# Reordering the attention-to-FFN tail across four engines, with earlier expert-bias and one-hot work on the vector engine

A Trainium2 kernel in raw Bass, reviewed for correctness before it was run.

## The reference

~~~python
import numpy as np
import jax
import jax.numpy as jnp
def _softmax(x, axis=-1):
    return jax.nn.softmax(x, axis=axis)
def _gelu(x):
    return jax.nn.gelu(x, approximate=True)
def _silu(x):
    return jax.nn.silu(x)
def _sigmoid(x):
    return jax.nn.sigmoid(x)
def _layernorm(x, axis=-1, eps=1e-05):
    m = jnp.mean(x, axis=axis, keepdims=True)
    v = jnp.var(x, axis=axis, keepdims=True)
    return (x - m) / jnp.sqrt(v + eps)
def _scatter_add(tgt, idx, src, axis=0):
    return tgt.at[idx].add(src)
def _segment_sum(src, seg, n):
    return jax.ops.segment_sum(src, seg, n)
kernel_name = 'mk_lm_tower_d1_tok_ids512_r4_9d927a'
def setup_inputs(seed: int=0):
    np.random.seed(seed)
    _w = jnp.asarray
    def _rec_inputs():
        import jax
        import jax.numpy as jnp
        _rk = jax.random.key(seed)
        x = jax.random.randint(jax.random.fold_in(_rk, 1), (2, 2048), 0, 64, jnp.int32)
        return x
    x = _rec_inputs()
    def _L0_tok_setup():
        import jax, jax.numpy as jnp
        import numpy as np
        key = jax.random.key(seed)
        k1, k2 = jax.random.split(key)
        N_SYMBOLS, D = (64, 128)
        B, T = (64, 256)
        val = np.sqrt(3.0) * np.sqrt(2.0 / (N_SYMBOLS + D))
        weight = jax.random.uniform(k1, (N_SYMBOLS, D), jnp.float32, -val, val)
        x = jax.random.randint(k2, (B, T), 0, N_SYMBOLS, dtype=jnp.int64)
        end_ids = jnp.arange(2, dtype=jnp.int64)
        return {'weight': weight, 'x': x, 'end_ids': end_ids}
    _L0_tok_all = _L0_tok_setup()
    _L0_tok_in = {k: v for k, v in _L0_tok_all.items() if k in ('weight', 'end_ids')}
    del _L0_tok_all
    def _L0_attn_setup():
        import jax, jax.numpy as jnp
        import numpy as np
        EPS = 1e-05
        def _layernorm(x):
            mu = x.mean(axis=-1, keepdims=True)
            var = x.var(axis=-1, keepdims=True)
            return (x - mu) / jnp.sqrt(var + EPS)
        key = jax.random.key(seed)
        k1, k2, k3, k4, k5 = jax.random.split(key, 5)
        B, T, E, H = (8, 512, 128, 8)
        d = E // H
        return {'input1': jax.random.normal(k1, (B, T, E), dtype=jnp.float32), 'Wq': jax.random.normal(k2, (H, d), dtype=jnp.float32) * 0.1, 'Wk': jax.random.normal(k3, (H, d), dtype=jnp.float32) * 0.1, 'Wv': jax.random.normal(k4, (H, d, d), dtype=jnp.float32) * 0.1, 'Wm': jax.random.normal(k5, (E, E), dtype=jnp.float32) * 0.05}
    _L0_attn_all = _L0_attn_setup()
    _L0_attn_in = {k: v for k, v in _L0_attn_all.items() if k in ('Wq', 'Wk', 'Wv', 'Wm')}
    del _L0_attn_all
    def _L0_ffn_setup():
        import jax, jax.numpy as jnp
        import numpy as np
        D = 128
        E = 8
        K = 2
        EXP = 4
        LN_EPS = 1e-05
        key = jax.random.key(seed)
        ks = jax.random.split(key, 8)
        B, T = (8, 512)
        Dh = D * EXP
        x = jax.random.normal(ks[0], (B, T, D), dtype=jnp.float32)
        ln_g = jnp.ones((D,), dtype=jnp.float32)
        ln_b = jnp.zeros((D,), dtype=jnp.float32)
        lim_r = np.sqrt(6.0 / (D + E)).astype(np.float32)
        w_r = jax.random.uniform(ks[1], (E, D), dtype=jnp.float32, minval=-lim_r, maxval=lim_r)
        b_r = jnp.zeros((E,), dtype=jnp.float32)
        lim1 = np.sqrt(6.0 / (D + Dh)).astype(np.float32)
        W1 = jax.random.uniform(ks[2], (E, D, Dh), dtype=jnp.float32, minval=-lim1, maxval=lim1)
        b1 = jnp.zeros((E, Dh), dtype=jnp.float32)
        W2 = jax.random.uniform(ks[3], (E, Dh, D), dtype=jnp.float32, minval=-lim1, maxval=lim1)
        b2 = jnp.zeros((E, D), dtype=jnp.float32)
        return {'x': x, 'ln_g': ln_g, 'ln_b': ln_b, 'w_r': w_r, 'b_r': b_r, 'W1': W1, 'b1': b1, 'W2': W2, 'b2': b2}
    _L0_ffn_all = _L0_ffn_setup()
    _L0_ffn_in = {k: v for k, v in _L0_ffn_all.items() if k in ('ln_g', 'ln_b', 'w_r', 'b_r', 'W1', 'b1', 'W2', 'b2')}
    del _L0_ffn_all
    return {'x': x, 'L0_tok_weight': _L0_tok_in['weight'], 'L0_tok_end_ids': _L0_tok_in['end_ids'], 'L0_attn_Wq': _L0_attn_in['Wq'], 'L0_attn_Wk': _L0_attn_in['Wk'], 'L0_attn_Wv': _L0_attn_in['Wv'], 'L0_attn_Wm': _L0_attn_in['Wm'], 'L0_ffn_ln_g': _L0_ffn_in['ln_g'], 'L0_ffn_ln_b': _L0_ffn_in['ln_b'], 'L0_ffn_w_r': _L0_ffn_in['w_r'], 'L0_ffn_b_r': _L0_ffn_in['b_r'], 'L0_ffn_W1': _L0_ffn_in['W1'], 'L0_ffn_b1': _L0_ffn_in['b1'], 'L0_ffn_W2': _L0_ffn_in['W2'], 'L0_ffn_b2': _L0_ffn_in['b2']}
def reference(x, L0_tok_weight, L0_tok_end_ids, L0_attn_Wq, L0_attn_Wk, L0_attn_Wv, L0_attn_Wm, L0_ffn_ln_g, L0_ffn_ln_b, L0_ffn_w_r, L0_ffn_b_r, L0_ffn_W1, L0_ffn_b1, L0_ffn_W2, L0_ffn_b2):
    import jax
    import jax.numpy as jnp
    def _L0_tok_ref(weight, x, end_ids):
        import jax, jax.numpy as jnp
        import numpy as np
        emb = weight[x]
        end_vecs = weight[end_ids] * jnp.asarray(1.5, weight.dtype)
        B, T, D = emb.shape
        def step(carry, inp):
            vec, has = carry
            e_t, x_t = inp
            eq = x_t[:, None] == end_ids[None, :]
            is_end = eq.any(axis=1)
            idx = jnp.argmax(eq, axis=1)
            out = e_t + jnp.where((has & ~is_end)[:, None], vec, jnp.zeros((), e_t.dtype))
            new_vec = jnp.where(is_end[:, None], end_vecs[idx], vec)
            new_has = has | is_end
            return ((new_vec, new_has), out)
        init = (jnp.zeros((B, D), emb.dtype), jnp.zeros((B,), dtype=bool))
        _, outs = jax.lax.scan(step, init, (emb.transpose(1, 0, 2), x.T), reverse=True)
        return outs.transpose(1, 0, 2)
    def _L0_attn_ref(input1, Wq, Wk, Wv, Wm):
        import jax, jax.numpy as jnp
        import numpy as np
        EPS = 1e-05
        def _layernorm(x):
            mu = x.mean(axis=-1, keepdims=True)
            var = x.var(axis=-1, keepdims=True)
            return (x - mu) / jnp.sqrt(var + EPS)
        B, T, E = input1.shape
        H, d = Wq.shape
        xn = _layernorm(input1)
        xh = xn.reshape(B, T, H, d)
        Q = jnp.einsum('bthd,hd->bht', xh, Wq)
        K = jnp.einsum('bthd,hd->bht', xh, Wk)
        V = jnp.einsum('bthd,hde->bhte', xh, Wv)
        A = -(Q[:, :, :, None] - K[:, :, None, :]) ** 2
        P = jax.nn.softmax(A / d ** 0.5, axis=-1)
        O = jnp.einsum('bhts,bhse->bhte', P, V)
        head_result = O.transpose(0, 2, 1, 3).reshape(B, T, E)
        return head_result @ Wm + input1
    def _L0_ffn_ref(x, ln_g, ln_b, w_r, b_r, W1, b1, W2, b2):
        import jax, jax.numpy as jnp
        import numpy as np
        D = 128
        E = 8
        K = 2
        EXP = 4
        LN_EPS = 1e-05
        B, T, d = x.shape
        mu = jnp.mean(x, axis=-1, keepdims=True)
        var = jnp.mean(jnp.square(x - mu), axis=-1, keepdims=True)
        h = (x - mu) * jax.lax.rsqrt(var + LN_EPS) * ln_g + ln_b
        logits = jnp.einsum('btd,ed->bte', h, w_r) + b_r
        topk_vals, topk_idx = jax.lax.top_k(logits, K)
        gates = jax.nn.softmax(topk_vals, axis=-1)
        hf = h.reshape(B * T, d)
        hid = jax.nn.gelu(jnp.einsum('nd,edf->nef', hf, W1) + b1, approximate=False)
        expert_stack = jnp.einsum('nef,efd->ned', hid, W2) + b2
        idx_flat = topk_idx.reshape(B * T, K)
        gates_flat = gates.reshape(B * T, K)
        gathered = jnp.take_along_axis(expert_stack, idx_flat[:, :, None], axis=1)
        mixed = jnp.sum(gathered * gates_flat[:, :, None], axis=1).reshape(B, T, d)
        return x + mixed
    h = _L0_tok_ref(L0_tok_weight, x, L0_tok_end_ids)
    h = h + _L0_attn_ref(_layernorm(h, axis=-1), L0_attn_Wq, L0_attn_Wk, L0_attn_Wv, L0_attn_Wm)
    h = h + _L0_ffn_ref(_layernorm(h, axis=-1), L0_ffn_ln_g, L0_ffn_ln_b, L0_ffn_w_r, L0_ffn_b_r, L0_ffn_W1, L0_ffn_b1, L0_ffn_W2, L0_ffn_b2)
    return h
_drawn_inputs = setup_inputs
def setup_inputs(seed=0):
    import zlib
    import numpy as np
    out = dict(_drawn_inputs(seed))
    spreads = {'L0_ffn_ln_g': (1.0, 0.2),
     'L0_ffn_ln_b': (0.0, 0.1),
     'L0_ffn_b_r': (0.0, 0.359),
     'L0_ffn_b1': (0.0, 0.294),
     'L0_ffn_b2': (0.0, 0.1)}
    factors = {'L0_attn_Wq': 5.748, 'L0_attn_Wk': 6.091}
    for name, (base, spread) in spreads.items():
        noise = np.random.default_rng([zlib.crc32(name.encode()), seed]).standard_normal(out[name].shape)
        drawn = base * np.exp(spread * noise) if base else spread * noise
        out[name] = jnp.asarray(drawn.astype(out[name].dtype))
    for name, factor in factors.items():
        out[name] = (out[name] * factor).astype(out[name].dtype)
    return out
~~~

## The kernel before

This version passed the check below.

Parts that the change does not touch are left out, as marked.

~~~python
from contextlib import ExitStack
import numpy as np
import concourse.bass as bass
from concourse import mybir
F32 = mybir.dt.float32
F32R = mybir.dt.float32r
BF16 = mybir.dt.bfloat16
I32 = mybir.dt.int32
ALU = mybir.AluOpType
ACT = mybir.ActivationFunctionType
AX = mybir.AxisListType
P = 128
B, T, D = 2, 2048, 128
SYM = 64
STATES = 3
CLS = STATES * SYM
ROWS = B * CLS
NT = ROWS // P
H, HD = 8, 16
HA = HD + 1
VB = 2 * HA
LOW = 32
KR = LOW + B * H
Q_HI, Q_LO = 2 * LOW, 3 * LOW
E, DH = 8, 512
FT = DH // P
J = T // P
EPS = 1e-5
HALF = 64
PAIRS = H // 2
ABSENT = 1e18
BANK = 512
UNITS = NT * PAIRS
HT = 2 * B
def build(nc, x, weight, end_ids, columns, wv, wm, b_r, w1, ffn_columns, b2, w2, out):
    ctx = ExitStack()
    with ctx:
        def sb(name, shape, dt=F32):
            return ctx.enter_context(nc.sbuf_tensor(name, shape, dt))
        def sem(name):
            return ctx.enter_context(nc.semaphore(name))
        ps = ctx.enter_context(nc.psum_tensor("ps", [P, 8, BANK], F32))
# ... lines 43 to 50 left out
        br_row = sb("br_row", [P, E])
        ffn_cols = sb("ffn_cols", [P, E + E * FT])
        wr_t = ffn_cols[:, 0:E]
        b1_col = ffn_cols[:, E:].rearrange("p (e t) -> p e t", e=E)
        b2_rows = sb("b2_rows", [P, E, D])
        w1_f = sb("w1_f", [P, E, DH])
        w2_f = sb("w2_f", [P, E, FT, D])
        w1_hi = sb("w1_hi", [P, E, DH], F32R)
        w1_lo = sb("w1_lo", [P, E, DH], F32R)
# ... lines 60 to 62 left out
        half_of_row = sb("half_of_row", [P, 2])
        iota_part = sb("iota_part", [P, 1])
        iota_row = sb("iota_row", [P, SYM], BF16)
        iota_code = sb("iota_code", [P, STATES])
# ... lines 67 to 71 left out
        before = sb("before", [P, E, E])
        neg_half = sb("neg_half", [P, NT])
        warm = sb("warm", [P, 1])
        warm2 = sb("warm2", [P, 1])
        x_f = sb("x_f", [P, B, J])
        ends_f = sb("ends_f", [P, 2])
# ... lines 78 to 93 left out
        cls_dram = nc.dram_tensor("cls_dram", [1, B * J * P], BF16).ap()
# ... lines 95 to 112 left out
        count_half = sb("count_half", [P, B * STATES, 2])
        v_cnt = sb("v_cnt", [P, STATES, PAIRS, P])
        base_scale = sb("base_scale", [P, NT])
        base_shift = sb("base_shift", [P, NT])
        prob = sb("prob", [P, PAIRS, STATES, ROWS])
        prob_flat = prob[:].rearrange("p k s q -> p (k s q)")
        hot_sym = (prob_flat[:, 0:SYM * B * J // 2].bitcast(BF16)
# ... lines 120 to 122 left out
        cls_all = sb("cls_all", [P, B * J, P], BF16)
        rden = sb("rden", [P, NT, PAIRS, 2])
        heads = sb("heads", [P, NT, PAIRS, 2, HD])
        heads_t = sb("heads_t", [P, NT, P])
        h1 = sb("h1", [P, NT, D])
        stats3 = sb("stats3", [P, NT, 6])
        mv3 = sb("mv3", [P, NT, 2])
        var3 = sb("var3", [P, NT, 2])
        rstd3 = sb("rstd3", [P, NT, 2])
        hn = sb("hn", [P, NT, D])
        hn_t = sb("hn_t", [P, ROWS])
# ... lines 134 to 146 left out
        tab = sb("tab", [P, NT, 2, D], F32R)
        hid = prob_flat[:, 0:2 * FT * ROWS].rearrange("p (k t r) -> p k t r", k=2, t=FT)
        y = w1_f[:].rearrange("p e (j d) -> p (e j) d", d=D).rearrange("p (b j) d -> p b j d", b=B)
        x_in = sem("x_in")
# ... lines 151 to 170 left out
        rstd_ready = sem("rstd_ready")
        var3_ready = sem("var3_ready")
        rstd3_ready = sem("rstd3_ready")
        xn_ready = sem("xn_ready")
        xf_ready = sem("xf_ready")
# ... lines 176 to 227 left out
        hnt_ready = sem("hnt_ready")
        hn_split = sem("hn_split")
        logit_done = sem("logit_done")
        logit_read = sem("logit_read")
# ... lines 232 to 250 left out
        BK_QUERY, BK_KEY, BK_CLS = 4, 3, 2
        DIRECT_BANKS = (0, 1)
        TURNED_BANKS = (2, 4, 5)
        NEAR_BANKS = (3, 2, 1)
        O_BANKS = (7, 6)
        CHAIN_BANKS = (3, 0, 3)
        ROUTE_BANKS = (4, 5, 4)
        FIRST_BANKS = (1, 2, 6)
        FIRST_DOWN = (7, 5, 4)
        TILE_COLS = (slice(0, P), slice(P, 2 * P), slice(HALF, HALF + P))
        HOT_RUN = J // 2
        HOT_STEPS = HT * J // HOT_RUN
        Y_GROUPS = B * J // 2
        OUTPUTS = [(0, 1), (1, 1)] + [(g, 2) for g in range(2, Y_GROUPS - 2, 2)] + [(Y_GROUPS - 2, 1), (Y_GROUPS - 1, 1)]
        SMALL = 3
        def heads_parts(i):
            return (1, 3, 4)[i]
        def tile(i):
            return slice(i * P, (i + 1) * P)
        def att_bank(i):
            return CHAIN_BANKS[i]
        def down_bank(e, i):
            return FIRST_DOWN[i] if e == 0 else 4 + ((e - 1) * NT + i) % 4
        def weigh_step(e, i):
            return NT + 2 * NT * e + (NT if e == E - 1 else 0) + i + 1
        def bias_step(e, i):
            return NT + 2 * NT * e + (0 if e == E - 1 else NT) + i + 1
        def direct_bank(n):
            return ps[:, DIRECT_BANKS[n % 2], 0:CLS * 2]
        def turned_bank(n):
            return ps[:, TURNED_BANKS[n % 3], 0:ROWS]
        block = ctx.enter_context(nc.Block())
        @block.sync
        def _(sp):
            sp.dma_start(x_i[:], x.rearrange("b (p j) -> p b j", p=P)).then_inc(x_in, 16)
            sp.dma_start(emb[:], weight).then_inc(emb_in, 16)
            sp.dma_start(wv_rows[:], wv).then_inc(wv_in, 16)
            for i in range(4):
                sp.dma_start(w1_f[:, 2 * i:2 * i + 2, :],
                             w1[2 * i:2 * i + 2].rearrange("e d f -> d e f")).then_inc(w1_in[i], 16)
            for i in range(4):
                for e in (2 * i, 2 * i + 1):
                    sp.dma_start(w2_f[:, e], w2[e].rearrange("(t f) d -> f t d", f=P)).then_inc(w2_in[i], 16)
            sp.dma_start(b2_rows[:].rearrange("p e d -> p (e d)"), b2.to_broadcast([P, E * D])).then_inc(b2_in, 16)
            sp.wait_ge(clsrow_ready, 1)
            sp.dma_start(cls_dram.rearrange("o (k p) -> (o k) p", p=P), cls_row[:]).then_inc(clsdram_out, 16)
            sp.wait_ge(clsdram_out, 16)
# ... lines 298 to 306 left out
        def _(pool):
# ... lines 308 to 312 left out
            def settle():
                pool.wait_ge(pool_step, n)
            G = nc.gpsimd
            step(G.memset(ident[:], 0.0))
# ... lines 317 to 320 left out
            G.affine_select(out=ident[:], in_=ident[:], compare_op=ALU.not_equal, fill=1.0,
                            base=0, pattern=[[-1, P]], channel_multiplier=1).then_inc(ident_ready, 1)
            G.iota(iota_part[:], pattern=[[0, 1]], base=0, channel_multiplier=1,
                   allow_small_or_imprecise_dtypes=True).then_inc(ident_ready, 1)
            G.iota(iota_row[:], pattern=[[1, SYM]], base=0, channel_multiplier=0,
# ... lines 326 to 331 left out
            G.iota(iota_code[:], pattern=[[1, STATES]], base=0, channel_multiplier=0,
                   allow_small_or_imprecise_dtypes=True).then_inc(iota_ready, 1)
            step(G.memset(neg_half[:], -0.5))
            step(G.memset(batch_sel[:, 0], 1.0))
            step(G.memset(batch_sel[:, 1], 0.0))
# ... lines 337 to 347 left out
                                 base=STATES - 1, pattern=[[0, 1]], channel_multiplier=-1))
            step(G.affine_select(out=own_batch[:, 1:2], in_=own_batch[:, 1:2], compare_op=ALU.is_ge, fill=0.0,
                                 base=-STATES, pattern=[[0, 1]], channel_multiplier=1))
            for b in range(B):
                step(G.affine_select(out=state_absent[:], in_=state_absent[:], compare_op=ALU.not_equal,
                                     fill=ABSENT, base=-STATES * b, pattern=[[-1, STATES]],
                                     channel_multiplier=1))
                settle()
            G.affine_select(out=before[:], in_=before[:], compare_op=ALU.is_gt, fill=0.0, base=0,
                            pattern=[[1, E], [-1, E]], channel_multiplier=0).then_inc(select_ready, 1)
            step(G.memset(keys_hl[:].bitcast(F32), 0.0))
            settle()
            G.memset(keys_hl[Q_HI:Q_HI + H].bitcast(F32), -1.0).then_inc(key_zero, 1)
            G.memset(keys_hl[Q_LO:Q_LO + H].bitcast(F32), -1.0).then_inc(key_zero, 1)
            pool.wait_ge(key_zero, 2)
            pool.wait_ge(var_ready, 1)
            G.tensor_tensor(rstd[:, 1, 0:2], var[:, 1, 0:2], neg_half[:, 0:2], ALU.pow).then_inc(rstd_ready, 1)
            def low_w1(e):
                pool.wait_ge(w1_hi_ready, e)
                G.tensor_tensor(w1_lo[:, e], w1_f[:, e], w1_hi[:, e].bitcast(F32), ALU.subtract).then_inc(w1_lo_ready, 1)
            def roots(i):
                for k in (1, 0):
                    pool.wait_ge(var3_ready, 2 * i + 2 - k)
                    G.tensor_tensor(rstd3[:, i, k:k + 1], var3[:, i, k:k + 1], neg_half[:, 0:1],
                                    ALU.pow).then_inc(rstd3_ready, 1)
            pool.wait_ge(var_ready, 2)
            G.tensor_tensor(rstd[:, 0], var[:, 0], neg_half[:], ALU.pow).then_inc(rstd_ready, 1)
            def weigh_counts():
                pool.wait_ge(values_copied, 2)
                pool.wait_ge(row_masks, 2)
                step(G.tensor_tensor(count_half[:], count[:].unsqueeze(2)
                                     .to_broadcast([P, B * STATES, 2]), half_of_row[:].unsqueeze(1)
                                     .to_broadcast([P, B * STATES, 2]), ALU.mult))
                settle()
                pool.wait_ge(value_zero, 1)
                for b in range(B):
                    G.tensor_copy(v_cnt[:, :, :, b * VB:(b + 1) * VB].rearrange("p s k (m e) -> p s k m e", m=2)[..., HD],
                                  count_half[:, b * STATES:(b + 1) * STATES].unsqueeze(2)
                                  .to_broadcast([P, STATES, PAIRS, 2])).then_inc(v_ready, 1)
            def weigh_values(b):
                heads_of = [P, PAIRS, 2, HD]
                for st in range(STATES):
                    G.tensor_tensor(v_cnt[:, st, :, b * VB:(b + 1) * VB].rearrange("p k (m e) -> p k m e", m=2)[..., 0:HD],
                                    v_rows[:, st * D:(st + 1) * D].rearrange("p (k m e) -> p k m e", k=PAIRS, m=2),
                                    count_half[:, b * STATES + st].unsqueeze(1).unsqueeze(3).to_broadcast(heads_of),
                                    ALU.mult).then_inc(v_ready, 1)
            weigh_counts()
            weigh_values(0)
            weigh_values(1)
            pool.wait_ge(base_coef, 1)
            for i in range(NT):
                G.tensor_scalar(u_h0[:, i], h0[:, i], base_scale[:, i:i + 1], base_shift[:, i:i + 1], ALU.mult,
                                ALU.add).then_inc(u_ready, 1)
            pool.wait_ge(side_ready, PAIRS - 1)
            pool.wait_ge(last_side, 2)
            for e in range(1, 6):
                low_w1(e)
            for i in range(NT):
                roots(i)
            for e in range(6, E):
                low_w1(e)
        @block.scalar
        def _(act):
            act.dma_start(ends_i[:], end_ids.to_broadcast([P, 2])).then_inc(end_in, 16)
            act.dma_start(cols[:], columns).then_inc(cols_in, 16)
            for dst, src in ((wm_sb[:], wm), (br_row[:], b_r.to_broadcast([P, E])), (ffn_cols[:], ffn_columns)):
                act.dma_start(dst, src).then_inc(small_in, 16)
            act.wait_ge(ident_ready, 2)
            nc.scalar.activation(warm[:], iota_part[:], ACT.Exp, scale=-1.0)
            act.wait_ge(query_zero, 1)
            act.wait_ge(row_masks, 1)
            nc.scalar.activation(query_side[0:KR].rearrange("p (b q) -> p b q", b=B),
                                 batch_of_row[0:KR].unsqueeze(2).to_broadcast([KR, B, CLS]), ACT.Copy).then_inc(batch_rows, 1)
            nc.scalar.activation(v_cnt[:, :, :, B * VB:P].rearrange("p s k n -> p (s k) n"),
                                 ident[:, 0:P - B * VB].unsqueeze(1).to_broadcast([P, STATES * PAIRS, P - B * VB]),
                                 ACT.Copy, scale=0.0).then_inc(value_zero, 1)
            for n, (a, z) in enumerate(((0, 2), (2, 3))):
                act.wait_ge(h0_done, n + 1)
                nc.scalar.activation(h0[:, a:z], ps[:, BK_H0, a * D:z * D].rearrange("p (t d) -> p t d", d=D),
# ... lines 427 to 434 left out
            def spread_near(i):
                act.wait_ge(closest_ready, PAIRS * (i + 1))
                nc.scalar.activation(near[:, i], closest[:, i].unsqueeze(2).to_broadcast([P, H, SYM]), ACT.Square,
                                     scale=0.5).then_inc(near_ready, 1)
            def exps(i, k):
                act.wait_ge(shift_ready, i * PAIRS + k + 1)
                p = prob[:, k, :, tile(i)]
                nc.scalar.activation(p, p, ACT.Exp, scale=-1.0).then_inc(prob_ready, 1)
            def turn_heads(i):
                act.wait_ge(headst_done, i + 1)
                nc.scalar.activation(heads_t[:, i], ps[:, att_bank(i), 2 * P:3 * P], ACT.Copy).then_inc(headst_ready, 1)
            def take_residual(i):
                act.wait_ge(mean_read, i + 1)
                nc.scalar.activation(h1[:, i], ps[:, att_bank(i), 3 * P:4 * P], ACT.Copy).then_inc(h1_ready, 1)
            def take_rows(i):
                act.wait_ge(hnt_done, i + 1)
                nc.scalar.activation(hn_t[:, tile(i)], ps[:, ROUTE_BANKS[i], 0:P], ACT.Identity, scale=g_col,
# ... lines 452 to 475 left out
            nc.scalar.activation(v_rows[:], ps[:, BK_QV, 0:STATES * D], ACT.Copy).then_inc(values_copied, 1)
            act.wait_ge(cols_in, 16)
            for n in range(0, 3):
                squares(n)
            spread_near(0)
            for n in range(3, 6):
                squares(n)
            exps(0, 0)
            for n in range(6, 9):
                squares(n)
            exps(0, 1)
            spread_near(1)
            for n in range(9, 12):
                squares(n)
            exps(0, 2)
            spread_near(2)
            exps(0, 3)
            for k in range(PAIRS):
                exps(1, k)
            turn_heads(0)
            exps(2, 0)
            exps(2, 1)
            exps(2, 2)
            take_residual(0)
            exps(2, 3)
            nc.scalar.activation(warm2[:], iota_part[:], ACT.Gelu)
            act.wait_ge(small_in, 16 * SMALL)
            def first_gelu(i, f):
                act.wait_ge(first_done, i + 1)
                nc.scalar.activation(hid[:, 0, f, tile(i)], ps[:, FIRST_BANKS[i], f * P:(f + 1) * P], ACT.Gelu,
                                     bias=b1_col[:, 0, f:f + 1]).then_inc(first_ready, 1)
            take_rows(0)
            turn_heads(1)
            turn_heads(2)
            take_residual(1)
            first_gelu(0, 0)
            take_rows(1)
            first_gelu(0, 1)
            take_residual(2)
            first_gelu(0, 2)
            first_gelu(0, 3)
            first_gelu(1, 0)
            take_rows(2)
            for f in range(1, FT):
                first_gelu(1, f)
            for f in range(FT):
                first_gelu(2, f)
            for e in range(1, E):
                for f in range(FT):
                    n = (e - 1) * FT + f
                    if n == 1:
                        act.wait_ge(gap_ready, 1)
                        nc.scalar.activation(pair_tanh[:], pair_gap[:], ACT.Tanh).then_inc(tanh_ready, 1)
                    act.wait_ge(up_done, n + 1)
                    if e >= 2:
                        act.wait_ge(down_done, NT * (e - 1))
                    nc.scalar.activation(hid[:, e % 2, f], ps[:, f, 0:ROWS], ACT.Gelu,
                                         bias=b1_col[:, e, f:f + 1]).then_inc(gelu_ready, 1)
            for g in range(Y_GROUPS):
                act.wait_ge(y_done, g + 1)
                nc.scalar.activation(y[:, g * 2 // J, g * 2 % J:g * 2 % J + 2],
                                     ps[:, g % 8, :].rearrange("p (j k d) -> p j k d", j=2, k=2)[:, :, 0],
                                     ACT.Copy).then_inc(y_hi, 1)
        @block.vector
        def _(dve):
# ... lines 541 to 547 left out
            V = nc.vector
# ... lines 549 to 571 left out
            for s, k in ((1, 1), (2, 0)):
                step(V.tensor_scalar(end_hot[:, s:s + 1], iota_part[0:SYM], ends_f[0:SYM, k:k + 1], 1.5,
                                     ALU.is_equal, ALU.mult))
            settle()
# ... lines 576 to 656 left out
            V.tensor_tensor(query_side[Q_LO:Q_LO + H].rearrange("p (b q) -> p b q", b=B),
                            ps[Q_LO:Q_LO + H, BK_QUERY, 0:CLS].unsqueeze(1).to_broadcast([H, B, CLS]),
                            query_side[Q_LO:Q_LO + H].bitcast(F32).rearrange("p (b q) -> p b q", b=B),
                            ALU.subtract).then_inc(query_split, 1)
            def residual_coefficients():
                dve.wait_ge(rstd_ready, 2)
                step(V.tensor_scalar(base_scale[:], rstd[:, 0], 1.0, None, ALU.add))
# ... lines 664 to 678 left out
            def closest_keys(i, k):
                n = i * PAIRS + k
                dve.wait_ge(direct_done, n + 1)
                V.tensor_reduce(closest[:, i, 2 * k:2 * k + 2],
                                direct_bank(n).rearrange("p (s m c) -> p m s c", s=STATES, m=2), AX.XY, ALU.min,
                                apply_absolute_value=True).then_inc(closest_ready, 1)
            def shift(i, k):
                dve.wait_ge(square_ready, STATES * (k + 1))
                dve.wait_ge(neart_done, i + 1)
# ... lines 688 to 690 left out
            def class_ids():
                for t, a, z, own, first in ((0, 0, P, 1, 0), (1, 0, HALF, 1, P), (1, HALF, P, 0, -1), (2, 0, HALF, 0, -1),
                                            (2, HALF, P, 1, -HALF), (3, 0, P, 1, HALF)):
                    step(V.tensor_scalar(hot_id[a:z, t:t + 1], iota_part[a:z], float(own), float(first), ALU.mult,
                                         ALU.add))
            def normalise_heads(i):
                dve.wait_ge(o_done, PAIRS * (i + 1))
                o = (ps[:, O_BANKS[i % 2]].rearrange("p (k n) -> p k n", k=PAIRS)[:, :, 0:B * VB]
                     .rearrange("p k (b m e) -> p b k m e", b=B, m=2))
                rows = ((0, P, i // 2),) if i != 1 else ((0, HALF, 0), (HALF, P, 1))
                for a, z, b in rows:
                    step(V.reciprocal(rden[a:z, i], o[a:z, b, :, :, HD]))
                settle()
                for a, z, b in rows:
                    V.tensor_tensor(heads[a:z, i], o[a:z, b, :, :, 0:HD], rden[a:z, i].unsqueeze(3)
                                    .to_broadcast([z - a, PAIRS, 2, HD]), ALU.mult).then_inc(heads_ready, 1)
            def residual(i):
                dve.wait_ge(att_done, i + 1)
                V.bn_stats(stats3[:, i], ps[:, att_bank(i), 3 * P:4 * P]).then_inc(mean_read, 1)
                dve.wait_ge(mean_read, i + 1)
                step(V.bn_aggr(mv3[:, i], stats3[:, i]))
                settle()
                V.tensor_scalar(var3[:, i, 1:2], mv3[:, i, 1:2], 1.0 + EPS, EPS * EPS, ALU.mult, ALU.add).then_inc(var3_ready, 1)
                V.tensor_scalar(var3[:, i, 0:1], mv3[:, i, 1:2], EPS, None, ALU.add).then_inc(var3_ready, 1)
            def double_norm(i):
                dve.wait_ge(rstd3_ready, 2 * i + 1)
                dve.wait_ge(h1_ready, i + 1)
                V.tensor_scalar(hn[:, i], h1[:, i], mv3[:, i, 0:1], rstd3[:, i, 1:2], ALU.subtract, ALU.mult).then_inc(hn_ready, 1)
            def split_rows(i):
                c = slice(i * P, (i + 1) * P)
                dve.wait_ge(hnt_ready, i + 1)
                V.tensor_copy(hn_hi[:, c], hn_t[:, c]).then_inc(hn_split, 1)
                dve.wait_ge(hn_split, 2 * i + 1)
                V.tensor_tensor(hn_lo[:, c], hn_t[:, c], hn_hi[:, c].bitcast(F32), ALU.subtract).then_inc(hn_split, 1)
            def read_logits(i):
                dve.wait_ge(logit_done, i + 1)
                V.tensor_tensor(logit[:, i], ps[:, ROUTE_BANKS[i], P:P + E], br_row[:], ALU.add).then_inc(logit_read, 1)
            def base_rows(i):
                dve.wait_ge(rstd3_ready, 2 * i + 2)
                step(V.tensor_scalar(acc[:, i], h1[:, i], mv3[:, i, 0:1], rstd3[:, i, 0:1], ALU.subtract, ALU.mult))
                settle()
                V.tensor_tensor(acc[:, i], h1[:, i], acc[:, i], ALU.add).then_inc(acc_step, 1)
            spread_keys(0)
            spread_keys(1)
            spread_keys(2)
            for k in range(PAIRS):
                closest_keys(0, k)
                if k == 0:
                    residual_coefficients()
            closest_keys(1, 0)
            closest_keys(1, 1)
            shift(0, 0)
            closest_keys(1, 2)
            closest_keys(1, 3)
            shift(0, 1)
            closest_keys(2, 0)
            closest_keys(2, 1)
            shift(0, 2)
            closest_keys(2, 2)
            closest_keys(2, 3)
            shift(0, 3)
            shift(1, 0)
            shift(1, 1)
            normalise_heads(0)
            shift(1, 2)
            shift(1, 3)
            shift(2, 0)
            shift(2, 1)
            dve.wait_ge(small_in, 16 * SMALL)
            residual(0)
            shift(2, 2)
            normalise_heads(1)
            shift(2, 3)
            double_norm(0)
            normalise_heads(2)
            residual(1)
            double_norm(1)
            residual(2)
            split_rows(0)
            double_norm(2)
            read_logits(0)
            split_rows(1)
            base_rows(0)
            split_rows(2)
            read_logits(1)
            read_logits(2)
            dve.wait_ge(logit_read, NT)
            pairs = [P, NT, E, E]
            other = logit[:].unsqueeze(2).to_broadcast(pairs)
            own = logit[:].unsqueeze(3).to_broadcast(pairs)
            step(V.tensor_tensor(tie, other, own, ALU.is_equal))
            step(V.tensor_tensor(above[:], other, own, ALU.is_gt))
            settle()
            step(V.tensor_tensor(tie, tie, before[:].unsqueeze(1).to_broadcast(pairs), ALU.mult))
            settle()
            step(V.tensor_tensor(above[:], above[:], tie, ALU.add))
            settle()
            step(V.tensor_reduce(rank[:], above[:], AX.X, ALU.add))
            settle()
            step(V.scalar_tensor_tensor(out=pair_logit[:], in0=rank[:], scalar=2.0, in1=logit[:], op0=ALU.is_lt,
                                        op1=ALU.mult))
            step(V.tensor_scalar(pair_half[:], rank[:], 2.0, 0.5, ALU.is_lt, ALU.mult))
            settle()
            step(V.tensor_reduce(pair_sum[:, :, 0], pair_logit[:], AX.X, ALU.add))
            settle()
# ... lines 796 to 798 left out
            step(V.scalar_tensor_tensor(out=gate[:], in0=pair_tanh[:], scalar=1.0, in1=pair_half[:], op0=ALU.add, op1=ALU.mult))
            def weigh_bias(e, i):
                dve.wait_ge(acc_step, bias_step(e, i) - NT)
                V.scalar_tensor_tensor(out=acc[:, i], in0=b2_rows[:, e], scalar=gate[:, i, e:e + 1], in1=acc[:, i],
                                       op0=ALU.mult, op1=ALU.add).then_inc(acc_step, 1)
            def weigh(e, i):
                dve.wait_ge(down_done, e * NT + i + 1)
                dve.wait_ge(acc_step, weigh_step(e, i) - NT)
                V.scalar_tensor_tensor(out=acc[:, i], in0=ps[:, down_bank(e, i), 0:D], scalar=gate[:, i, e:e + 1],
                                       in1=acc[:, i], op0=ALU.mult, op1=ALU.add).then_inc(acc_step, 1)
            def make_table(i):
                dve.wait_ge(acc_step, weigh_step(E - 1, i))
                V.tensor_copy(tab[:, i, 0], acc[:, i]).then_inc(table_ready, 1)
                dve.wait_ge(table_ready, 2 * i + 1)
                V.tensor_tensor(tab[:, i, 1], acc[:, i], tab[:, i, 0].bitcast(F32), ALU.subtract).then_inc(table_ready, 1)
            def one_hot(g):
                t, j = g // (J // HOT_RUN), g % (J // HOT_RUN) * HOT_RUN
                dve.wait_ge(clsall_in, 16)
                k = t // 2 * J + j
                V.tensor_scalar(hot[:, t, j:j + HOT_RUN], cls_all[:, k:k + HOT_RUN],
                                hot_id[:, t:t + 1], None, ALU.is_equal).then_inc(hot_out, 1)
            base_rows(1)
            base_rows(2)
            class_ids()
            settle()
            dve.wait_ge(b2_in, 16)
            for e in range(E - 1):
                for i in range(NT):
                    weigh(e, i)
                for i in range(NT):
                    weigh_bias(e, i)
                one_hot(e)
            for i in range(NT):
                weigh_bias(E - 1, i)
            one_hot(HOT_STEPS - 1)
            for i in range(NT):
                weigh(E - 1, i)
                make_table(i)
            for g in range(Y_GROUPS):
                dve.wait_ge(y_hi, g + 1)
                dst = y[:, g * 2 // J, g * 2 % J:g * 2 % J + 2]
                V.tensor_tensor(dst, ps[:, g % 8, :].rearrange("p (j k d) -> p j k d", j=2, k=2)[:, :, 1], dst,
                                ALU.add).then_inc(y_ready, 1)
        @block.tensor
        def _(pe):
            M = nc.tensor.matmul
            gathered = gather[:].rearrange("k s c -> k (s c)")
            def embed(i):
                return M(ps[:, BK_H0, i * D:(i + 1) * D], gathered[:, TILE_COLS[i]], emb[:], start=True, stop=True)
            def emit_counts(q):
                pe.wait_ge(hot_ready, q + 1)
                for j in range(q * J // 4, (q + 1) * J // 4):
                    mm = M(ps[0:B * STATES, BK_CNT, 128:128 + B * SYM], hot_code[:, j].rearrange("p b s -> p (b s)"),
                           hot_sym[:, j].rearrange("p b c -> p (b c)"), start=(j == 0), stop=(j == J - 1))
                return mm
            pe.wait_ge(total_ready, B)
            pe.wait_ge(ident_ready, 2)
# ... lines 856 to 895 left out
            def wait_side(k):
                if k < PAIRS - 1:
                    pe.wait_ge(side_ready, k + 1)
                else:
                    pe.wait_ge(last_side, 2)
            def direct(n):
                i, k = n // PAIRS, n % PAIRS
                if i == 0:
                    wait_side(k)
# ... lines 905 to 925 left out
            def turn_near(i):
# ... lines 927 to 929 left out
                elif i == 1:
                    pe.wait_ge(square_ready, PAIRS * STATES - 2)
                for k in range(PAIRS):
                    mm = nc.tensor.transpose(ps[:, NEAR_BANKS[i], k * P:(k + 1) * P],
                                             near[:, i, 2 * k:2 * k + 2].rearrange("p m c -> p (m c)"), ident[:])
                mm.then_inc(neart_done, 1)
            def weighted(i, k):
                pe.wait_ge(prob_ready, i * PAIRS + k + 1)
                if i == 0 and k == 0:
                    pe.wait_ge(clsrow_ready, 1)
# ... lines 940 to 946 left out
            def turn_back(i):
                pe.wait_ge(heads_ready, heads_parts(i))
                if i == 0:
                    pe.wait_ge(shift_ready, PAIRS)
                nc.tensor.transpose(ps[:, att_bank(i), 2 * P:3 * P], heads[:, i].rearrange("p k m d -> p (k m d)"),
                                    ident[:]).then_inc(headst_done, 1)
            def output(i):
# ... lines 954 to 958 left out
                M(ps[:, att_bank(i), 3 * P:4 * P], heads_t[:, i], wm_sb[:], start=False, stop=True).then_inc(att_done, 1)
            def turn_rows(i):
                pe.wait_ge(hn_ready, i + 1)
                if i == 2:
                    pe.wait_ge(logit_read, 1)
                nc.tensor.transpose(ps[:, ROUTE_BANKS[i], 0:P], hn[:, i], ident[:]).then_inc(hnt_done, 1)
            def route(i):
                pe.wait_ge(hnt_ready, i + 1)
                M(ps[:, ROUTE_BANKS[i], P:P + E], hn_t[:, i * P:(i + 1) * P], wr_t, start=True, stop=True).then_inc(logit_done, 1)
# ... lines 968 to 988 left out
            turned(9)
            direct(9)
            turned(10)
            turned(11)
            weighted(0, 1)
            direct(10)
            direct(11)
            weighted(0, 2)
            turn_near(1)
            weighted(0, 3)
            turn_near(2)
            weighted(1, 0)
            weighted(1, 1)
            turn_back(0)
            weighted(1, 2)
            output(0)
            weighted(1, 3)
            weighted(2, 0)
            weighted(2, 1)
            weighted(2, 2)
            turn_rows(0)
            weighted(2, 3)
            def first_up(i, f):
                if f == 0:
                    pe.wait_ge(hnt_ready, i + 1)
                    if i == 0:
                        pe.wait_ge(w1_in[0], 16)
                        pe.wait_ge(shift_ready, UNITS)
                    if i == 2:
                        pe.wait_ge(heads_ready, heads_parts(1))
                mm = M(ps[:, FIRST_BANKS[i], f * P:(f + 1) * P], w1_f[:, 0, f * P:(f + 1) * P], hn_t[:, tile(i)],
                       start=True, stop=True)
                if f == FT - 1:
                    mm.then_inc(first_done, 1)
            def first_down(i):
                if i == 0:
                    pe.wait_ge(w2_in[0], 32)
                    pe.wait_ge(heads_ready, heads_parts(2))
                else:
                    pe.wait_ge(logit_read, i + 1)
                for f in range(FT):
                    pe.wait_ge(first_ready, FT * i + f + 1)
                    mm = M(ps[:, FIRST_DOWN[i], 0:D], hid[:, 0, f, tile(i)], w2_f[:, 0, f], start=(f == 0), stop=(f == FT - 1))
                mm.then_inc(down_done, 1)
            turn_back(1)
            turn_back(2)
            output(1)
            first_up(0, 0)
            first_up(0, 1)
            output(2)
            first_up(0, 2)
            first_up(0, 3)
            route(0)
            turn_rows(1)
            route(1)
            for f in range(FT):
                first_up(1, f)
            turn_rows(2)
            first_down(0)
            route(2)
            for f in range(FT):
                first_up(2, f)
            first_down(1)
            def up(e, f):
                k = (e - 1) * FT + f
                pe.wait_ge(w1_lo_ready, e)
                if k >= 4:
                    pe.wait_ge(gelu_ready, k - 3)
                elif f == 0:
                    pe.wait_ge(hn_split, 2 * NT)
                    pe.wait_ge(h1_ready, NT)
                    pe.wait_ge(first_ready, 2 * FT)
                dst = ps[:, f, 0:ROWS]
                c = slice(f * P, (f + 1) * P)
                M(dst, w1_hi[:, e, c], hn_hi[:], start=True, stop=False)
                M(dst, w1_hi[:, e, c], hn_lo[:], start=False, stop=False)
                return M(dst, w1_lo[:, e, c], hn_hi[:], start=False, stop=True)
            def down(e, i):
                m = (e - 1) * NT + i
                if i == 0:
                    pe.wait_ge(w2_in[e // 2], 32)
                    pe.wait_ge(gelu_ready, FT * e)
                if m >= 4:
                    pe.wait_ge(acc_step, weigh_step(1 + (m - 4) // NT, (m - 4) % NT))
                elif m == 0:
                    pe.wait_ge(first_ready, NT * FT)
                    pe.wait_ge(acc_step, weigh_step(0, NT - 1))
                for f in range(FT):
                    mm = M(ps[:, down_bank(e, i), 0:D], hid[:, e % 2, f, tile(i)], w2_f[:, e, f], start=(f == 0), stop=(f == FT - 1))
                mm.then_inc(down_done, 1)
            for e in range(1, E):
                for f in range(FT):
                    up(e, f).then_inc(up_done, 1)
                for i in range(NT):
# ... lines 1083 to 1086 left out
            for i in range(NT):
                down(E - 1, i)
            pe.wait_ge(gelu_ready, (E - 1) * FT)
            pe.wait_ge(hot_out, HOT_STEPS)
            for g in range(Y_GROUPS):
                b, j0 = g * 2 // J, g * 2 % J
                pe.wait_ge(table_ready, 4 if g < 4 else 6)
                if g >= 8:
                    pe.wait_ge(y_ready, g - 7)
                whole, shared = ((0, 0), (1, 1)) if b == 0 else ((3, 2), (2, 1))
                for k in range(2):
                    dst = ps[:, g % 8, k * 2 * D:(k + 1) * 2 * D]
# ... lines 1099 to 1101 left out
def kernel(**inputs):
# ... lines 1103 to 1105 left out
    laid = {
# ... lines 1107 to 1113 left out
        "w1": pre["L0_ffn_W1"],
        "ffn_columns": np.concatenate([pre["L0_ffn_w_r"].T, pre["L0_ffn_b1"].reshape(E * FT, P).T], 1),
        "b2": pre["L0_ffn_b2"].reshape(1, E * D),
        "w2": pre["L0_ffn_W2"],
# ... lines 1118 to 1120 left out
    for name, a in laid.items():
        a = np.ascontiguousarray(a)
        arrays[f"in_{name}"] = a
        args.append(nc.dram_tensor(f"in_{name}", a.shape, mybir.dt.from_np(a.dtype), kind="ExternalInput").ap())
    args.append(nc.dram_tensor("out_y", (B, T, D), F32, kind="ExternalOutput").ap())
    build(nc, *args)
    r = run_bass_kernel_spmd(nc, [arrays], core_ids=[0])
    return r.results[0]["out_y"]
~~~

## The change

The change reschedules the stretch between the last attention tile and the expert loop so that the critical chain (heads, output projection, double norm, transpose, routing, first expert) is issued with fewer stalls. The Pool engine computes the three roots that `double_norm` needs before the three that only `base_rows` needs, and holds its last two `low_w1` calls until the row splits are done. Bias accumulation and one-hot construction move into the first four expert steps, leaving the later steps with only the weighted expert sums. `weigh_step`, `bias_step` and the `rstd3_ready` thresholds are rewritten to match.

~~~diff
--- before.py
+++ after.py
@@ -270,12 +270,15 @@
         def att_bank(i):
             return CHAIN_BANKS[i]
         def down_bank(e, i):
             return FIRST_DOWN[i] if e == 0 else 4 + ((e - 1) * NT + i) % 4
+        EARLY = E // 2
         def weigh_step(e, i):
-            return NT + 2 * NT * e + (NT if e == E - 1 else 0) + i + 1
+            if e < EARLY:
+                return NT + 3 * NT * e + i + 1
+            return NT + 3 * NT * EARLY + NT * (e - EARLY) + i + 1
         def bias_step(e, i):
-            return NT + 2 * NT * e + (0 if e == E - 1 else NT) + i + 1
+            return NT + 3 * NT * (e // 2) + NT + NT * (e % 2) + i + 1
         def direct_bank(n):
             return ps[:, DIRECT_BANKS[n % 2], 0:CLS * 2]
         def turned_bank(n):
             return ps[:, TURNED_BANKS[n % 3], 0:ROWS]
@@ -364,13 +367,12 @@
             G.tensor_tensor(rstd[:, 1, 0:2], var[:, 1, 0:2], neg_half[:, 0:2], ALU.pow).then_inc(rstd_ready, 1)
             def low_w1(e):
                 pool.wait_ge(w1_hi_ready, e)
                 G.tensor_tensor(w1_lo[:, e], w1_f[:, e], w1_hi[:, e].bitcast(F32), ALU.subtract).then_inc(w1_lo_ready, 1)
-            def roots(i):
-                for k in (1, 0):
-                    pool.wait_ge(var3_ready, 2 * i + 2 - k)
-                    G.tensor_tensor(rstd3[:, i, k:k + 1], var3[:, i, k:k + 1], neg_half[:, 0:1],
-                                    ALU.pow).then_inc(rstd3_ready, 1)
+            def root(i, k):
+                pool.wait_ge(var3_ready, 2 * i + 2 - k)
+                G.tensor_tensor(rstd3[:, i, k:k + 1], var3[:, i, k:k + 1], neg_half[:, 0:1],
+                                ALU.pow).then_inc(rstd3_ready, 1)
             pool.wait_ge(var_ready, 2)
             G.tensor_tensor(rstd[:, 0], var[:, 0], neg_half[:], ALU.pow).then_inc(rstd_ready, 1)
             def weigh_counts():
                 pool.wait_ge(values_copied, 2)
@@ -401,10 +403,12 @@
             pool.wait_ge(side_ready, PAIRS - 1)
             pool.wait_ge(last_side, 2)
             for e in range(1, 6):
                 low_w1(e)
-            for i in range(NT):
-                roots(i)
+            for k in (1, 0):
+                for i in range(NT):
+                    root(i, k)
+            pool.wait_ge(hn_split, 2 * NT)
             for e in range(6, E):
                 low_w1(e)
         @block.scalar
         def _(act):
@@ -492,32 +496,29 @@
             exps(0, 3)
             for k in range(PAIRS):
                 exps(1, k)
             turn_heads(0)
-            exps(2, 0)
-            exps(2, 1)
-            exps(2, 2)
+            for k in range(PAIRS):
+                exps(2, k)
             take_residual(0)
-            exps(2, 3)
-            nc.scalar.activation(warm2[:], iota_part[:], ACT.Gelu)
             act.wait_ge(small_in, 16 * SMALL)
             def first_gelu(i, f):
                 act.wait_ge(first_done, i + 1)
                 nc.scalar.activation(hid[:, 0, f, tile(i)], ps[:, FIRST_BANKS[i], f * P:(f + 1) * P], ACT.Gelu,
                                      bias=b1_col[:, 0, f:f + 1]).then_inc(first_ready, 1)
-            take_rows(0)
             turn_heads(1)
             turn_heads(2)
             take_residual(1)
+            take_rows(0)
+            nc.scalar.activation(warm2[:], iota_part[:], ACT.Gelu)
+            take_residual(2)
+            take_rows(1)
             first_gelu(0, 0)
-            take_rows(1)
             first_gelu(0, 1)
-            take_residual(2)
             first_gelu(0, 2)
             first_gelu(0, 3)
-            first_gelu(1, 0)
             take_rows(2)
-            for f in range(1, FT):
+            for f in range(FT):
                 first_gelu(1, f)
             for f in range(FT):
                 first_gelu(2, f)
             for e in range(1, E):
@@ -712,9 +713,9 @@
                 settle()
                 V.tensor_scalar(var3[:, i, 1:2], mv3[:, i, 1:2], 1.0 + EPS, EPS * EPS, ALU.mult, ALU.add).then_inc(var3_ready, 1)
                 V.tensor_scalar(var3[:, i, 0:1], mv3[:, i, 1:2], EPS, None, ALU.add).then_inc(var3_ready, 1)
             def double_norm(i):
-                dve.wait_ge(rstd3_ready, 2 * i + 1)
+                dve.wait_ge(rstd3_ready, i + 1)
                 dve.wait_ge(h1_ready, i + 1)
                 V.tensor_scalar(hn[:, i], h1[:, i], mv3[:, i, 0:1], rstd3[:, i, 1:2], ALU.subtract, ALU.mult).then_inc(hn_ready, 1)
             def split_rows(i):
                 c = slice(i * P, (i + 1) * P)
@@ -725,19 +726,18 @@
             def read_logits(i):
                 dve.wait_ge(logit_done, i + 1)
                 V.tensor_tensor(logit[:, i], ps[:, ROUTE_BANKS[i], P:P + E], br_row[:], ALU.add).then_inc(logit_read, 1)
             def base_rows(i):
-                dve.wait_ge(rstd3_ready, 2 * i + 2)
+                dve.wait_ge(rstd3_ready, NT + i + 1)
                 step(V.tensor_scalar(acc[:, i], h1[:, i], mv3[:, i, 0:1], rstd3[:, i, 0:1], ALU.subtract, ALU.mult))
                 settle()
                 V.tensor_tensor(acc[:, i], h1[:, i], acc[:, i], ALU.add).then_inc(acc_step, 1)
             spread_keys(0)
             spread_keys(1)
+            residual_coefficients()
             spread_keys(2)
             for k in range(PAIRS):
                 closest_keys(0, k)
-                if k == 0:
-                    residual_coefficients()
             closest_keys(1, 0)
             closest_keys(1, 1)
             shift(0, 0)
             closest_keys(1, 2)
@@ -753,27 +753,24 @@
             shift(1, 1)
             normalise_heads(0)
             shift(1, 2)
             shift(1, 3)
-            shift(2, 0)
-            shift(2, 1)
+            for k in range(PAIRS):
+                shift(2, k)
             dve.wait_ge(small_in, 16 * SMALL)
             residual(0)
-            shift(2, 2)
             normalise_heads(1)
-            shift(2, 3)
+            normalise_heads(2)
             double_norm(0)
-            normalise_heads(2)
             residual(1)
+            residual(2)
             double_norm(1)
-            residual(2)
             split_rows(0)
             double_norm(2)
             read_logits(0)
             split_rows(1)
-            base_rows(0)
+            read_logits(1)
             split_rows(2)
-            read_logits(1)
             read_logits(2)
             dve.wait_ge(logit_read, NT)
             pairs = [P, NT, E, E]
             other = logit[:].unsqueeze(2).to_broadcast(pairs)
@@ -816,22 +813,21 @@
                 dve.wait_ge(clsall_in, 16)
                 k = t // 2 * J + j
                 V.tensor_scalar(hot[:, t, j:j + HOT_RUN], cls_all[:, k:k + HOT_RUN],
                                 hot_id[:, t:t + 1], None, ALU.is_equal).then_inc(hot_out, 1)
-            base_rows(1)
-            base_rows(2)
+            for i in range(NT):
+                base_rows(i)
             class_ids()
             settle()
             dve.wait_ge(b2_in, 16)
             for e in range(E - 1):
                 for i in range(NT):
                     weigh(e, i)
-                for i in range(NT):
-                    weigh_bias(e, i)
-                one_hot(e)
-            for i in range(NT):
-                weigh_bias(E - 1, i)
-            one_hot(HOT_STEPS - 1)
+                if e < EARLY:
+                    for g in (2 * e, 2 * e + 1):
+                        for i in range(NT):
+                            weigh_bias(g, i)
+                        one_hot(g)
             for i in range(NT):
                 weigh(E - 1, i)
                 make_table(i)
             for g in range(Y_GROUPS):
@@ -1005,9 +1001,8 @@
             weighted(1, 3)
             weighted(2, 0)
             weighted(2, 1)
             weighted(2, 2)
-            turn_rows(0)
             weighted(2, 3)
             def first_up(i, f):
                 if f == 0:
                     pe.wait_ge(hnt_ready, i + 1)
@@ -1032,18 +1027,17 @@
                 mm.then_inc(down_done, 1)
             turn_back(1)
             turn_back(2)
             output(1)
-            first_up(0, 0)
-            first_up(0, 1)
+            turn_rows(0)
             output(2)
-            first_up(0, 2)
-            first_up(0, 3)
+            for f in range(FT):
+                first_up(0, f)
             route(0)
             turn_rows(1)
-            route(1)
             for f in range(FT):
                 first_up(1, f)
+            route(1)
             turn_rows(2)
             first_down(0)
             route(2)
             for f in range(FT):
~~~

## The check

The check is the build for the chip, then a run in the instruction-level simulator with its race detector on. The run must end, and the outputs must be finite and agree with the reference within bounds. The ways it can end:

A. it passes
B. a data race: two accesses to the same memory (SBUF, PSUM or DRAM) that nothing orders, a PSUM bank conflict among them
C. a semaphore race: a wait that different increments can meet, or an increment or clear that is not ordered with a wait and can change what the wait sees
D. deadlock or hang: instructions wait on each other for ever, whether the build finds the cycle, the simulator stops, or the run times out
E. NaN or inf turns up in an output or on the way
F. wrong values: finite, but they differ from the reference by more than the check allows
G. a read of memory that was never written or still holds another tile's data, or an access out of bounds
H. the build refuses the kernel: no space, an operand or instruction that the hardware rules do not allow, or a check of the builder such as low-precision accumulation
I. the chip stops the program with an error

## The review, before the run

**`acc_step` numbering.** `base_rows` gives 3 increments. Each `e < 4` then gives 3 weigh and 6 bias increments, and each later expert gives 3.
- `weigh_step(1,i)-3 = 10+i = bias_step(1,i)`.
- `bias_step(0,i)-3 = 4+i = weigh_step(0,i)`.
- `weigh_step(4,i)-3 = 37+i = bias_step(7,i)`.
- The last value is `weigh_step(7,2) = 51`, which equals the total.
- `down` still names the weigh step of `m-4`, the earlier user of its bank.
- `one_hot` runs for g = 0..7, eight steps, which matches `HOT_STEPS`. Safe, provided `hot` shares no storage (its declaration is not shown).

**`rstd3_ready`.** Pool order is now (0,1),(1,1),(2,1),(0,0),(1,0),(2,0). The waits `i + 1` and `NT + i + 1` fit, and the `var3_ready` waits of 1, 3, 5, 2, 4, 6 are met. Safe.

**Deadlock.**
- `output(1)` precedes `turn_rows(0)`, which needs only `hn_ready` 1 from `double_norm(0)`.
- `residual(1)` and `residual(2)` need `att_done` 2 and 3. `output(2)` needs heads that ACT turns before `take_residual(1)`.
- `root(2,1)` needs `residual(2)`, which DVE issues before `double_norm(1)`.
- `pool.wait_ge(hn_split, 2 * NT)` does not depend on `w1_lo` 6 or 7.
- `residual_coefficients` moves ahead of `spread_keys(2)` and `closest_keys(0, 0)`; its Pool source does not visibly depend on those calls.

No cycle was found.

**Routing banks 4 and 5.** `turn_rows(2)` waits `logit_read` 1 and `first_down(1)` waits `logit_read` 2. ACT reads of these banks are ordered by `hnt_ready`. Safe.

**Banks 1, 2, 6 and 7.** `shift_ready` and `heads_ready` still cover them.

**Bank 3, least trusted.** `CHAIN_BANKS = (3, 0, 3)`, so tiles 0 and 2 share this bank. ACT's `take_residual(0)` reads `ps[:, 3, 3P:4P]`. PE's `turn_back(2)` writes `ps[:, 3, 2P:3P]`. The bytes differ, but the bank and all four quadrants are the same. The Trainium skill's PSUM page says that two engines must be kept apart per bank and quadrant, even at disjoint columns.

The old version ordered this pair twice:
- ACT ran `take_residual(0)` before `exps(2, 3)`. PE's `weighted(2, 3)` waited `prob_ready` 12 before `turn_back(2)`.
- DVE ran `double_norm(0)`, which waits `h1_ready` 1, before `normalise_heads(2)`. That call raises `heads_ready` to 4, which `turn_back(2)` waits for.

The change removes both. All four `exps(2, k)` now precede `take_residual(0)`, so `prob_ready` 12 says nothing about the read. `normalise_heads(2)` now precedes `double_norm(0)`, so `heads_ready` 4 implies only that DVE's `bn_stats` of tile 0 finished, not that ACT's copy did.

`turn_back` itself waits only `pe.wait_ge(heads_ready, heads_parts(i))`, plus `shift_ready` for tile 0. `turn_heads(1)` follows the copy on ACT, but its `headst_ready` is consumed by `output(1)`, after `turn_back(2)` in PE order. No path of semaphores joins the two accesses.

In time the copy probably ends first, because `normalise_heads(2)` needs `weighted(2, 3)` and two vector operations after the last exponential. Only a detector that looks at actual overlap would therefore let it through.

The rest of the kernel orders accesses by whole bank. `take_residual` waits `mean_read` between two reads. `up` waits `h1_ready` although it writes columns 0:384 and the copy reads 384:512. `first_down` waits `logit_read` for disjoint columns.

**Data in bank 3.** `output(2)`, which overwrites the columns read, runs after `headst_ready` 3 and hence after the copy on ACT. The values themselves would be right.

**Numerics.** Only the order of the bias additions changes. No new uninitialised read, shape or dtype is visible.

Chances: A 0.27, B 0.63, C 0.02, D 0.03, E 0.01, F 0.02, G 0.01, H 0.005, I 0.005.

Forecast: B.

## The result

The version failed with a data race.

~~~text
PsumBankConflict: PSUM bank conflict (core 0): PE WRITE(ps) and the earlier Activation READ(ps) both use PSUM bank 3, partitions 0-31, and nothing orders them: the earlier instruction is Activation instruction #53 and engine PE is only synchronized with Activation instructions through #52. Two engines may not access one 2048-byte PSUM bank within the same 32-partition quadrant at the same time, reads included and whether or not their bytes overlap (here partitions 0-127 on Activation and 0-127 on PE): the bank is one single-ported RAM per partition and the hardware does not arbitrate. On trn2 the NEFF runs to completion and NRT reports TRAINIUM_NC_ERROR_TYPE_PSUM_COLLISION (NRT_EXEC_COMPLETED_WITH_ERR, code 1004), a colliding read can return corrupted data and a colliding Activation or DVE write is mostly dropped; measured for every pairing of a PE write, an Activation read or write and a DVE read or write in one block, clean across quadrants and across banks. Order the two with a semaphore wait, or put them on different banks. (neuron-cc's scheduler fences such pairs, in a pass concourse does not run; Tile serializes the accesses to each PSUM bank.)
Prior Instruction I-289 : ACT Activation wait:S[mean_read]>=1 out=[dt.float32@h1_set:[[384, 128], [1, 128]]] in=[dt.float32@ps_set+1920:[[4096, 128], [1, 128]], 0, 1, 0] func=ActivationFunctionType.Copy  update:S[h1_ready]++1
Current Instruction I-1079 :  PE Matmult wait:S[heads_ready]>=4 out=[dt.float32@ps_set+1792:[[4096, 128], [1, 128]]] in=[dt.float32@ident_set:[[128, 128], [1, 128]], dt.float32@heads_set+256:[[384, 128], [1, 128]]] start_tensor_calc=True stop_tensor_calc=True is_transpose=True tile_size=(128, 128) tile_position=(0, 0)  update:S[headst_done]++1
~~~

## The repair

A later version passed the same check. Against the failing version:

~~~diff
--- before.py
+++ after.py
@@ -938,18 +938,20 @@
                     pe.wait_ge(heads_ready, heads_parts(i - 2))
                 for st in range(STATES):
                     mm = M(ps[:, O_BANKS[i % 2], k * P:(k + 1) * P], prob[:, k, st, tile(i)], v_cnt[:, st, k],
                            start=(st == 0), stop=(st == STATES - 1))
                 mm.then_inc(o_done, 1)
             def turn_back(i):
                 pe.wait_ge(heads_ready, heads_parts(i))
                 if i == 0:
                     pe.wait_ge(shift_ready, PAIRS)
+                elif i == 2:
+                    pe.wait_ge(h1_ready, 1)
                 nc.tensor.transpose(ps[:, att_bank(i), 2 * P:3 * P], heads[:, i].rearrange("p k m d -> p (k m d)"),
                                     ident[:]).then_inc(headst_done, 1)
             def output(i):
                 if i == 0:
                     pe.wait_ge(small_in, 16 * SMALL)
                 pe.wait_ge(u_ready, i + 1)
                 pe.wait_ge(headst_ready, i + 1)
                 M(ps[:, att_bank(i), 3 * P:4 * P], ident[:], u_h0[:, i], start=True, stop=False)
                 M(ps[:, att_bank(i), 3 * P:4 * P], heads_t[:, i], wm_sb[:], start=False, stop=True).then_inc(att_done, 1)
~~~

## Why

The conflict lies in PSUM bank 3. `CHAIN_BANKS = (3, 0, 3)` gives tiles 0 and 2 the same bank through `att_bank(i)`.

**The two accesses.** A bank holds `BANK = 512` columns, so bank 3 starts at 1536.
- The tool's prior instruction reads `ps_set+1920`, which is bank 3 from column 384. It waits `mean_read` 1 and bumps `h1_ready`. That is `take_residual(0)`, reading `ps[:, att_bank(i), 3 * P:4 * P]`.
- The current instruction writes `ps_set+1792`, which is bank 3 from column 256. It reads `heads_set+256`; a tile of `heads` is 4 × 2 × 16 = 128 elements, so this is tile 2. It waits `heads_ready` 4 and bumps `headst_done`. That is the transpose in `turn_back(2)`.

The columns are disjoint, but the bank and partitions 0-127 are the same, and the checker's rule covers that.

**Three orders are visible before the change.**
- ACT issued `take_residual(0)` before `exps(2, 3)`. PE's `weighted(2, 3)` waits `prob_ready` 12, which is raised by `exps(2, 3)`, and it precedes `turn_back(2)`.
- DVE issued `double_norm(0)`, with its wait on `h1_ready` 1, before `normalise_heads(2)`. The latter brings `heads_ready` to 1 + 2 + 1 = 4, which `turn_back(2)` waits for.
- PE issued `turn_rows(0)` between `weighted(2, 2)` and `weighted(2, 3)`, ahead of `turn_back(2)`. It waits `hn_ready` 1, which `double_norm(0)` raises after its wait on `h1_ready` 1.

**The change removes all three.**
- On ACT, the loop `exps(2, k)` now finishes before `take_residual(0)`. The tool says that PE is synchronized with Activation "only" through #52 and that the read is #53. This fits `prob_ready` 12 covering `exps(2, 3)` and the copy being the next activation. The numbers were not counted from the start of the kernel, since some ACT lines are left out.
- On DVE, `normalise_heads(2)` now precedes `double_norm(0)`. `heads_ready` 4 then shows that tile 0's `bn_stats` has finished, but nothing about ACT's copy.
- On PE, `turn_rows(0)` now follows `output(1)` and hence `turn_back(2)`, so its wait on `hn_ready` 1 comes too late.
- No other semaphore helps. PE's next wait on ACT's later work is `headst_ready` 2 in `output(1)`, which comes after `turn_back(2)` in PE order.

**The repair.** In `turn_back` it adds `elif i == 2:` and `pe.wait_ge(h1_ready, 1)`. `take_residual` runs in tile order and is the only visible code that raises `h1_ready`, so 1 means that the copy of tile 0 has completed. PE cannot write bank 3 for tile 2 before that.

This is a cure: it orders the two accesses by the event that matters. It should close no cycle in the lines shown. The copy needs `mean_read` 1, hence `att_done` 1 from `output(0)`, which PE issues well before `turn_back(2)`. The repaired version passed.

**Not involved.** The repair leaves all other changed lines as they were, and the version passes with them:
- the new `weigh_step` and `bias_step` numbering;
- the split of `roots` into `root(i, k)` and the `rstd3_ready` thresholds;
- the Pool wait on `hn_split`;
- the moves of `take_rows`, `first_gelu`, `first_up`, `route` and `read_logits`;
- the earlier one-hot and bias steps.

**Not settled.** Restoring only the ACT order or only the DVE order should also restore a path from the read to the write, by the reasoning above; not run. Putting only `turn_rows(0)` back in its old place would by the code close a cycle: it would wait for `double_norm(0)`, which now follows `normalise_heads(2)`, which needs `weighted(2, 3)`; not run either. The message shows missing order. It does not show that the two instructions overlapped in simulated time.

## On a chip

It can do harm if the two overlap: by the Trainium skill's page "PSUM — Partial Sum Buffer", a PE write beside an Activation read of one bank and quadrant raises `PSUM_COLLISION` (status 1004) even at disjoint columns, and the read mostly returns wrong data, here the residual rows of tile 0 in `h1`. Whether they would overlap is not shown; in the code PE also waits for `weighted(2, 3)` and the DVE work of `normalise_heads(2)`, which makes it less likely but does not order it.

## The review in hindsight

The forecast and the place were both right: bank 3, `take_residual(0)` on ACT against `turn_back(2)` on PE. The deciding step was to find what had ordered the pair before and to test each path against the new issue order: "all four `exps(2, k)` now precede `take_residual(0)`, so `prob_ready` 12 says nothing about the read", and "`heads_ready` 4 implies only that DVE's `bn_stats` of tile 0 finished". It also ruled out `headst_ready` by placing `output(1)` after `turn_back(2)` in PE order.

Its list of old orders was one short. PE's `turn_rows(0)`, with its wait on `hn_ready` 1, also stood ahead of `turn_back(2)`, and the change moved it behind. The conclusion that no path joins the two accesses still held.

One sentence is too smooth. "The values themselves would be right" is not assured on a chip if the accesses overlap in time. It rests on `output(2)` not overwriting the columns early, but a colliding read can return wrong data without any overwrite.

The one way to pass that the review named for this pair was a checker that judges by actual overlap. The tool's wording, "nothing orders them", shows that it judges by order.

## What to carry to other kernels

When instructions are moved within an engine's stream, list the pairs that share a PSUM bank and quadrant across engines, and ask which semaphore value ordered each pair before. In this check, a wait on a later compute instruction's increment covers the compute instructions issued ahead of it on that engine, which says nothing of DMAs issued from its queue; moving an instruction behind that increment drops that cover while every count still adds up. Compare by bank and quadrant, not by columns, and let the writer wait on the semaphore that the reader itself raises.
